# A change to a kernel

A Trainium2 kernel in Tile for eight cores. Each change is traced through the code before it is run; then its result is given, and at the end why.

## The inputs

From the reference program:

~~~python
kernel_name = 'mk_conv_seq_d2_conv_nchw64_06bdce'
~~~

The reference program's inputs, by name, type and shape, before any split over the cores:

~~~text
x: bfloat16 [16, 64, 64, 64]
L0_conv_wq: bfloat16 [64, 64, 1, 1]
L0_conv_q_gamma: bfloat16 [64]
L0_conv_q_beta: bfloat16 [64]
L0_conv_q_mean: bfloat16 [64]
L0_conv_q_var: bfloat16 [64]
L0_conv_wk: bfloat16 [64, 64, 3, 3]
L0_conv_k_gamma: bfloat16 [64]
L0_conv_k_beta: bfloat16 [64]
L0_conv_k_mean: bfloat16 [64]
L0_conv_k_var: bfloat16 [64]
L0_conv_wv: bfloat16 [64, 64, 1, 1]
L0_conv_v_gamma: bfloat16 [64]
L0_conv_v_beta: bfloat16 [64]
L0_conv_v_mean: bfloat16 [64]
L0_conv_v_var: bfloat16 [64]
L0_conv_pos_h: bfloat16 [64, 3, 1]
L0_conv_pos_w: bfloat16 [64, 1, 3]
L0_conv_o_gamma: bfloat16 [64]
L0_conv_o_beta: bfloat16 [64]
L0_conv_o_mean: bfloat16 [64]
L0_conv_o_var: bfloat16 [64]
L1_conv_Wg: bfloat16 [32, 64]
L1_conv_bg: bfloat16 [32]
L1_conv_Wt: bfloat16 [32, 64]
L1_conv_bt: bfloat16 [32]
L1_conv_Wp: bfloat16 [32, 64]
L1_conv_bp: bfloat16 [32]
L1_conv_Ww: bfloat16 [64, 32]
L1_conv_bw: bfloat16 [64]
~~~

## The kernel

This version passes the check below.

~~~python
import ml_dtypes
import numpy as np
import concourse.bass as bass
import concourse.tile as tile
from concourse import mybir
BF = mybir.dt.bfloat16
F32 = mybir.dt.float32
I32 = mybir.dt.int32
ACT = mybir.ActivationFunctionType
ALU = mybir.AluOpType
AX = mybir.AxisListType
EPS = 1e-5
BOUND = 60.0
def input_shard_spec():
    return {"x": (("core_a", "core_b", "hbm"), None, None, None)}
POOL_EARLY = (2, 5)
POOL_LATE = (2, 5, 8, 7, 4)
def _consts():
    ident = np.eye(128, dtype=np.float32)
    p = np.arange(128)
    ih = np.arange(16)
    m16 = ((p[:, None] // 64 == ih[None, :] // 8) & ((p[:, None] % 64) // 8 == ih[None, :] % 8)).astype(np.float32)
    sab = np.zeros((128, 2, 32), np.float32)
    sab[:, 0, :16] = m16
    sab[:, 1, 16:] = m16
    dsel = np.zeros((128, 2), np.float32)
    dsel[32, 0] = 1.0
    dsel[96, 1] = 1.0
    blk = np.zeros((128, 2), np.float32)
    blk[:64, 0] = 1.0
    blk[64:, 1] = 1.0
    ones = np.zeros((128, 128), np.float32)
    ones[0] = 1.0
    return np.concatenate([ident, -ident, sab.reshape(128, 64), dsel, blk, ones], axis=1)
def kernel(tc, ins, outs):
    nc = tc.nc
    out = outs[0]
    g = {k.replace("L0_conv_", "").replace("L1_conv_", ""): v for k, v in ins.items()}
    cst_np = _consts()
    NCST = cst_np.shape[1]
    cst_d = nc.inline_tensor(cst_np.astype(ml_dtypes.bfloat16), name="consts")
    with (
        tc.sbuf_pool(name="cst", bufs=1) as cp,
        tc.sbuf_pool(name="big", bufs=1) as bp,
        tc.sbuf_pool(name="work", bufs=2) as wp,
        tc.sbuf_pool(name="pp", bufs=4) as ppool,
        tc.tile_pool(name="dr", bufs=1, space=bass.MemoryType.DRAM) as dp,
        nc.allow_low_precision(reason="bf16 attention weights"),
    ):
        xd = [bp.tile([128, 64, 64], BF, name=f"xd{i}") for i in range(2)]
        cst = cp.tile([128, NCST], BF, name="cst")
        wk_n = cp.tile([64, 64, 9], BF, name="wk_n")
        wqv_n = cp.tile([64, 2, 64], BF, name="wqv_n")
        par = cp.tile([32, 128], BF, name="par")
        wl = cp.tile([96, 64], BF, name="wl")
        wwn = cp.tile([64, 128], BF, name="wwn")
        prx = cp.tile([32, 128], BF, name="prx")
        warm = cp.tile([1, 8], F32, name="warm")
        nc.vector.memset(par[:], 0.0)
        nc.vector.memset(prx[:], 0.0)
        nc.vector.memset(wwn[:], 0.0)
        nc.vector.memset(warm[:], 0.0)
        nc.scalar.activation(warm[:], warm[:], ACT.Exp)
        names = [n + s for n in "kqvo" for s in ("_var", "_gamma", "_beta", "_mean")]
        def pload(eng, dst, r, src, rep, n):
            eng.dma_start(
                out=dst[r : r + 1, :].rearrange("p (r c) -> p r c", r=rep)[:, :, 0:n],
                in_=src.unsqueeze(0).unsqueeze(0).broadcast_to([1, rep, n]),
            )
        def xload(eng, i, lo, r0, r1):
            s = g["x"][i]
            if lo == 0:
                eng.dma_start(out=xd[i][0:64, r0:r1, :], in_=s[:, r0:r1, :])
            else:
                r1 = min(r1, 63)
                eng.dma_start(out=xd[i][64:128, r0:r1, :], in_=s[:, r0 + 1 : r1 + 1, :])
        nc.sync.dma_start(out=wk_n[:], in_=g["wk"].rearrange("o i a b -> o i (a b)"))
        nc.scalar.dma_start(out=cst[:], in_=cst_d[:, :])
        for i in range(2):
            for lo in range(2):
                xload(nc.sync if lo else nc.scalar, i, lo, 0, 16)
        for k, nm in enumerate(("wq", "wv")):
            (nc.sync if k else nc.scalar).dma_start(out=wqv_n[:, k, :], in_=g[nm].rearrange("o i a b -> o (i a b)"))
        for r, nm in enumerate(names):
            pload(nc.gpsimd if r >= 8 else (nc.sync if r % 2 else nc.scalar), par, r, g[nm][:], 2, 64)
        for k, nm in enumerate(("pos_h", "pos_w")):
            for r in range(2):
                nc.gpsimd.dma_start(out=prx[3 * k : 3 + 3 * k, 64 * r : 64 * r + 64], in_=g[nm].rearrange("c a b -> (a b) c"))
        pload(nc.gpsimd, prx, 6, g["bt"][:], 4, 32)
        pload(nc.gpsimd, prx, 7, g["bw"][:], 2, 64)
        pload(nc.gpsimd, prx, 8, g["bg"][:], 2, 32)
        for i in range(2):
            for lo in range(2):
                xload(nc.sync, i, lo, 16, 32)
        for k, nm in enumerate(("Wt", "Wp", "Wg")):
            nc.sync.dma_start(out=wl[32 * k : 32 * k + 32, :], in_=g[nm][:, :])
        nc.sync.dma_start(out=wwn[:, 0:32], in_=g["Ww"][:, :])
        for i in range(2):
            for lo in range(2):
                xload(nc.sync, i, lo, 32, 64)
        ident = cst[:, 0:128]
        nident = cst[:, 128:256]
        sab = cst[:, 256:320].rearrange("p (a k) -> p a k", a=2)
        dsel = cst[:, 320:322]
        blk = cst[:, 322:324]
        ones = cst[0:1, 324:452]
        wc = cp.tile([128, 8, 64], BF, name="wc")
        wsc = cp.tile([64, 11, 64], BF, name="wsc")
        nc.vector.memset(wc[64:128, 3:8, :], 0.0)
        for i in range(2):
            nc.vector.memset(xd[i][64:128, 63, :], 0.0)
        kE = bp.tile([128, 66, 66], BF, name="kE")
        vE = bp.tile([128, 66, 66], BF, name="vE")
        vO = bp.tile([128, 66, 64], BF, name="vO")
        for t in (kE, vE):
            nc.vector.memset(t[:, 0, :], 0.0)
            nc.vector.memset(t[:, 65, :], 0.0)
            nc.vector.memset(t[:, 1:65, 0:1], 0.0)
            nc.vector.memset(t[:, 1:65, 65:66], 0.0)
        nc.vector.memset(vO[:, 0, :], 0.0)
        nc.vector.memset(vO[:, 65, :], 0.0)
        q = [bp.tile([128, 512], BF, name=f"q{c}") for c in range(8)]
        xm = [bp.tile([128, 512], BF, name=f"xm{c}") for c in range(8)]
        tha = bp.tile([128, 4096], BF, name="tha")
        fia = bp.tile([128, 4096], BF, name="fia")
        gta = bp.tile([128, 32, 2, 64], BF, name="gta")
        ysl = bp.tile([128, 4096], BF, name="ysl")
        wpr = cp.tile([128, 4, 128], BF, name="wpr")
        nc.vector.memset(wpr[:], 0.0)
        nc.vector.memset(gta[:, :, :, 32:64], 0.0)
        nc.vector.memset(gta[:, :, :, 32:33], 1.0)
        th = [tha[:, 512 * c : 512 * c + 512] for c in range(8)]
        fi = [fia[:, 512 * c : 512 * c + 512] for c in range(8)]
        gt = [gta[:, 4 * c : 4 * c + 4] for c in range(8)]
        with tc.psum_pool(name="ps", bufs=1) as psp:
            cnt = {"l0": 0, "f1": 0, "f2": 0, "acc": 0}
            st = {}
            def bank(b, shape, dtype, name):
                return psp.tile(shape, dtype, name=name, tag=f"{name}_{b}", offset=2048 * b)
            def l0t(shape, dtype, name):
                cnt["l0"] += 1
                return bank(cnt["l0"] % 2, shape, dtype, name)
            def mm2(o, w, rhs, start, stop):
                for h in range(2):
                    s = slice(64 * h, 64 * h + 64)
                    nc.tensor.matmul(o[s], w[:, s], rhs, start=start, stop=stop, skip_group_check=True)
            order = [(1, 0), (2, 0), (1, 1), (2, 1), (1, 2), (2, 2), (0, 0), (0, 1), (0, 2)]
            for n, (a, b) in enumerate(order):
                nc.vector.tensor_copy(wsc[:, n, :], wk_n[:, :, 3 * a + b])
            wtp = l0t([128, 8, 64], BF, "wtp")
            for k in range(3):
                nc.tensor.transpose(wtp[:, k, :], wsc[:, 2 * k : 2 * k + 2].rearrange("p a b -> p (a b)"), ident[:64, :64])
            for k in range(3):
                nc.tensor.transpose(wtp[0:64, 3 + k, :], wsc[:, 6 + k, :], ident[:64, :64])
            for k in range(2):
                nc.tensor.transpose(wtp[0:64, 6 + k, :], wqv_n[:, k, :], ident[:64, :64])
            nc.vector.tensor_copy(wc[:, 0:3, :], wtp[:, 0:3, :])
            nc.vector.tensor_copy(wc[0:64, 3:8, :], wtp[0:64, 3:8, :])
            prm = cp.tile([128, 16], F32, name="prm")
            prm2 = cp.tile([128, 32], F32, name="prm2")
            pv4 = prm[:].rearrange("p (n s) -> p n s", s=4)
            inv = cp.tile([128, 4], F32, name="inv")
            bia = cp.tile([128, 4], F32, name="bia")
            half = cp.tile([128, 4], F32, name="half")
            nc.vector.memset(half[:], -0.5)
            def bnw():
                prm_ps = bank(5, [128, 32], BF, "prm_ps")
                nc.tensor.transpose(prm_ps[:], par[:], ident[:32, :32])
                nc.vector.tensor_scalar(inv[:], prm_ps[:, 0:16].rearrange("p (n s) -> p n s", s=4)[:, :, 0], EPS, None, ALU.add)
                nc.vector.tensor_copy(prm[:], prm_ps[:, 0:16])
                nc.gpsimd.tensor_tensor(inv[:], inv[:], half[:], ALU.pow)
                nc.vector.tensor_tensor(inv[:], inv[:], pv4[:, :, 1], ALU.mult)
                nc.vector.tensor_tensor(bia[:], inv[:], pv4[:, :, 3], ALU.mult)
                nc.vector.tensor_tensor(bia[:], pv4[:, :, 2], bia[:], ALU.subtract)
            def bnw2():
                nc.vector.tensor_tensor(inv[:, 2:3], inv[:, 2:3], inv[:, 3:4], ALU.mult)
                nc.vector.tensor_tensor(bia[:, 2:3], bia[:, 2:3], inv[:, 3:4], ALU.mult)
            pos = cp.tile([128, 3, 3], F32, name="pos")
            pos9 = pos[:].rearrange("p a b -> p (a b)")
            def posw():
                px_ps = bank(6, [128, 32], BF, "px_ps")
                nc.tensor.transpose(px_ps[:], prx[:], ident[:32, :32])
                nc.vector.tensor_copy(prm2[:], px_ps[:])
                nc.vector.tensor_tensor(pos[:], prm2[:, 0:3].unsqueeze(2).broadcast_to([128, 3, 3]), prm2[:, 3:6].unsqueeze(1).broadcast_to([128, 3, 3]), ALU.add)
            bth = cp.tile([128, 1], F32, name="bth")
            bwv = cp.tile([128, 1], F32, name="bwv")
            bgc = cp.tile([128, 1], BF, name="bgc")
            wld = cp.tile([96, 2, 64], BF, name="wld")
            wtT, wpT, wgT, wwT = (wpr[:, k, :] for k in range(4))
            def projw():
                nc.vector.tensor_scalar(bth[:], prm2[:, 6:7], 0.5, None, ALU.mult)
                nc.vector.tensor_copy(wld[:], wl[:].unsqueeze(1).broadcast_to([96, 2, 64]))
                nc.vector.tensor_copy(wwn[:, 64:96], wwn[:, 0:32])
                tp = bank(7, [128, 8, 64], BF, "tp")
                tpf = tp[:].rearrange("p a b -> p (a b)")
                nc.tensor.transpose(tpf[:, 0:96], wld[:].rearrange("p r c -> p (r c)"), ident[:96, :96])
                nc.tensor.transpose(tpf[:, 128:192], wwn[:], ident[:64, :64])
                for i in range(2):
                    sl = slice(64 * i, 64 * i + 64)
                    for k in range(2):
                        nc.vector.tensor_scalar(
                            wpr[sl, k, sl].rearrange("p (r d) -> p r d", r=2),
                            tpf[sl, 32 * k : 32 * k + 32].unsqueeze(1).broadcast_to([64, 2, 32]),
                            0.5 if k == 0 else 1.0, None, ALU.mult,
                        )
                    nc.vector.tensor_copy(wpr[sl, 2, 32 * i : 32 * i + 32], tpf[sl, 64:96])
                    nc.vector.tensor_copy(wpr[sl, 3, sl], tpf[sl, 128:192])
                nc.vector.tensor_copy(bgc[:], prm2[:, 8:9])
                bps = bank(6, [128, 1], F32, "bps")
                nc.tensor.matmul(bps[:], wwT, bgc[:], start=True, stop=True)
                nc.vector.tensor_tensor(bwv[:], bps[:], prm2[:, 7:8], ALU.add)
            def convk(c, part):
                r0 = 8 * c
                if part == 0:
                    st["kp"] = l0t([128, 8, 64], F32, "kp")
                kp = st["kp"]
                taps = [(1, 1), (1, 0), (1, 2), (0, 0), (0, 1), (0, 2)]
                for n, (a, b) in list(enumerate(taps))[3 * part : 3 + 3 * part]:
                    widx = b if a == 1 else 3 + b
                    lo = r0 if a == 1 else r0 - 1
                    o0 = max(0, -lo)
                    c0, c1 = (1, 64) if b == 0 else ((0, 63) if b == 2 else (0, 64))
                    for i in range(2):
                        nc.tensor.matmul(
                            kp[64 * i : 64 * i + 64, o0:8, c0:c1], wc[:, widx, :], xd[i][:, lo + o0 : lo + 8, c0 + b - 1 : c1 + b - 1],
                            start=(n == 0), stop=(n == 5), skip_group_check=True,
                        )
            def convk_ev(c, act):
                r0 = 8 * c
                o = kE[:, r0 + 1 : r0 + 9, 1:65]
                if act:
                    nc.scalar.activation(o, st["kp"][:], ACT.Identity, bias=bia[:, 0:1], scale=inv[:, 0:1])
                else:
                    nc.vector.tensor_scalar(o, st["kp"][:], inv[:, 0:1], bia[:, 0:1], ALU.mult, ALU.add)
            def conv1(c, widx, name):
                t = l0t([128, 8, 64], F32, name)
                for i in range(2):
                    nc.tensor.matmul(t[64 * i : 64 * i + 64], wc[:, widx, :], xd[i][:, 8 * c : 8 * c + 8, :], start=True, stop=True, skip_group_check=True)
                return t
            def convq(c):
                qp = conv1(c, 6, "qp")
                nc.scalar.activation(q[c][:].rearrange("p (h w) -> p h w", w=64), qp[:], ACT.Relu, bias=bia[:, 1:2], scale=inv[:, 1:2])
            def convv(c, act):
                r0 = 8 * c
                vp = conv1(c, 7, "vp")
                vd = vE[:, r0 + 1 : r0 + 9, 1:65]
                if act:
                    nc.scalar.activation(vd, vp[:], ACT.Identity, bias=bia[:, 2:3], scale=inv[:, 2:3])
                else:
                    nc.vector.tensor_scalar(vd, vp[:], inv[:, 2:3], bia[:, 2:3], ALU.mult, ALU.add)
                nc.gpsimd.tensor_copy(vO[:, r0 + 1 : r0 + 9, :], vE[:, r0 + 1 : r0 + 9, 1:65])
            def kpos(c):
                r0 = 8 * c
                st["qk", c] = kq = wp.tile([128, 9, 8, 64], BF, name="kq")
                for t in range(9):
                    dy, dx = divmod(t, 3)
                    nc.vector.tensor_scalar(kq[:, t], kE[:, r0 + dy : r0 + dy + 8, dx : dx + 64], 0.0, pos9[:, t : t + 1], ALU.max, ALU.add)
            def qkp(c):
                kq = st["qk", c][:].rearrange("p t h w -> p t (h w)")
                nc.vector.tensor_tensor(kq, kq, q[c][:].unsqueeze(1).broadcast_to([128, 9, 512]), ALU.mult)
            def logits(c):
                kq = st["qk", c]
                lA = l0t([128, 5, 64], F32, "lA")
                lB = l0t([128, 5, 64], F32, "lB")
                for o, t0, t1 in ((lA, 0, 5), (lB, 5, 9)):
                    for b in range(2):
                        for r in range(4):
                            nc.tensor.matmul(
                                o[32 * r : 32 * r + 32, 0 : t1 - t0, :], sab[:, b, :], kq[:, t0:t1, 2 * r + b, :],
                                start=(b == 0), stop=(b == 1), skip_group_check=True, tile_position=(0, 32 * r),
                            )
                st["lg", c] = lA, lB
                mx = wp.tile([128, 2, 64], F32, name="mx")
                nm = wp.tile([128, 64], BF, name="nm")
                nc.vector.tensor_reduce(mx[:, 0, :], lA[:].rearrange("p t n -> p n t"), AX.X, ALU.max)
                nc.vector.tensor_reduce(mx[:, 1, :], lB[:, 0:4].rearrange("p t n -> p n t"), AX.X, ALU.max)
                nc.vector.tensor_tensor(nm[:], mx[:, 0, :], mx[:, 1, :], ALU.max)
                st["nm", c] = nm
            def submax(c):
                lA, lB = st["lg", c]
                nm = st["nm", c]
                for o, n in ((lA, 5), (lB, 4)):
                    mm2(o[:, 0:n], nident, nm[:].unsqueeze(1).broadcast_to([128, n, 64]), False, True)
                P = wp.tile([128, 9, 64], BF, name="P")
                nc.scalar.activation(P[:, 0:5, :], lA[:], ACT.Exp)
                nc.scalar.activation(P[:, 5:9, :], lB[:, 0:4], ACT.Exp)
                st["P", c] = P
            def dens(c):
                P = st["P", c]
                den = st["lg", c][1][:, 4, :]
                for t in range(9):
                    mm2(den, ident, P[:, t, :], t == 0, t == 8)
                rd = wp.tile([128, 64], BF, name="rd")
                nc.vector.reciprocal(rd[:], den)
                nc.vector.tensor_tensor(P[:], P[:], rd[:].unsqueeze(1).broadcast_to([128, 9, 64]), ALU.mult)
                pd = dp.tile([128, 576], BF, name=f"pd{c}")
                nc.sync.dma_start(out=pd[:], in_=P[:].rearrange("p t n -> p (t n)"))
                st["ab", c] = ab = wp.tile([128, 8, 9, 64], BF, name="ab")
                abf = ab[:].rearrange("(g k) s t n -> k g s (t n)", k=8)
                for k in range(8):
                    (nc.gpsimd if c < 1 and k % 2 else nc.sync).dma_start(out=abf[k], in_=pd[:].rearrange("(s g) f -> g s f", g=16))
            def vwin(E, r0, dx, dy0, ndy):
                src, c0 = (vO, 0) if dx == 1 else (vE, dx)
                v = src[:, r0 + dy0 : r0 + dy0 + 8, c0 : c0 + 64]
                rs = v.ap[1][0]
                return bass.AP(v.tensor, v.offset, [list(v.ap[0]), [rs, ndy], [rs, 8], [1, 64]])
            def abv(c, dx, d0, nd):
                a = st["ab", c][:].rearrange("p s (a b) n -> p b a s n", b=3)
                return a[:, dx, d0 : d0 + nd]
            def ptaps(c):
                return POOL_EARLY if c < 2 else POOL_LATE
            def pvp(c):
                pt = ptaps(c)
                for t in pt:
                    dy, dx = divmod(t, 3)
                    w = abv(c, dx, dy, 1)
                    nc.gpsimd.tensor_tensor(w, vwin(None, 8 * c, dx, dy, 1), w, ALU.mult)
                ab = st["ab", c]
                for n, t in enumerate(pt[2:]):
                    o = pt[n % 2]
                    nc.gpsimd.tensor_tensor(ab[:, :, o, :], ab[:, :, o, :], ab[:, :, t, :], ALU.add)
            def pvd(c, dx):
                dys = [dy for dy in range(3) if dy * 3 + dx not in ptaps(c)]
                if not dys:
                    return
                w = abv(c, dx, dys[0], len(dys))
                nc.vector.tensor_tensor(w, vwin(None, 8 * c, dx, dys[0], len(dys)), w, ALU.mult)
            def sig(c, part):
                sord = [t for t in (0, 3, 6, 1, 4, 7, 2, 5, 8) if t not in ptaps(c)] + list(ptaps(c)[:2])
                h = len(sord) // 2
                if part == 0:
                    st["sm"] = l0t([128, 8, 64], F32, "sm")
                for n, t in list(enumerate(sord))[0 if part == 0 else h : h if part == 0 else len(sord)]:
                    mm2(st["sm"], ident, st["ab", c][:, :, t, :], n == 0, n == len(sord) - 1)
            def xout(c):
                xo = xm[c][:].rearrange("p (h w) -> p h w", w=64)
                if c < 2:
                    nc.scalar.activation(xo, st["sm"][:], ACT.Relu, bias=bia[:, 3:4])
                else:
                    nc.vector.tensor_scalar(xo, st["sm"][:], bia[:, 3:4], 0.0, ALU.add, ALU.max)
            def pth(c):
                tps = l0t([128, 512], F32, "tps")
                mm2(tps, wtT, xm[c][:], True, True)
                if c < 2:
                    nc.scalar.activation(th[c], tps[:], ACT.Identity, bias=bth[:])
                else:
                    nc.vector.tensor_scalar(th[c], tps[:], bth[:], None, ALU.add)
            def pfi(c):
                fps = l0t([128, 512], F32, "fps")
                mm2(fps, wpT, xm[c][:], True, True)
                nc.vector.tensor_copy(fi[c], fps[:])
            def pgt(c):
                gp = l0t([128, 4, 2, 32], F32, "gp")
                for m in range(4):
                    mm2(gp[:, m].rearrange("p a b -> p (a b)"), xm[c][:, 128 * m : 128 * m + 128], wgT[:, 0:64], True, True)
                nc.vector.tensor_copy(gt[c][:, :, :, 0:32], gp[:])
            acc = {}
            pend = []
            def qk1(o, j, mt, i):
                s = slice(64 * i, 64 * i + 64)
                nc.tensor.matmul(o, fia[s, 128 * mt : 128 * mt + 128], th[j][s, :], start=True, stop=True)
            def av(u):
                j, mt, ps = u
                for i in range(2):
                    nc.tensor.matmul(
                        acc[j][64 * i : 64 * i + 64, :], gta[:, mt, i, :], ps[i],
                        start=(mt == 0), stop=(mt == 31), skip_group_check=True,
                    )
            def unit(j, mt, wide):
                if j not in acc:
                    acc[j] = bank(2 + (j if j < 3 else (j + 1) % 2), [128, 512], F32, "acc")
                if wide:
                    cnt["f2"] += 1
                    ft = bank(4 + 2 * (cnt["f2"] % 2), [128, 2, 512], F32, "fw")
                    pt = ppool.tile([128, 2, 512], BF, tag="p2", name="pw")
                    for i in range(2):
                        qk1(ft[:, i], j, mt, i)
                    nc.scalar.activation(pt[:], ft[:], ACT.Exp)
                    ps = [pt[:, 0], pt[:, 1]]
                else:
                    fts = []
                    for i in range(2):
                        cnt["f1"] += 1
                        fts.append(bank(5 + cnt["f1"] % 3, [128, 512], F32, "ft"))
                        qk1(fts[i][:], j, mt, i)
                    ps = []
                    for i in range(2):
                        pt = ppool.tile([128, 512], BF, tag=f"p1{i}", name="pt")
                        nc.scalar.activation(pt[:], fts[i][:], ACT.Exp)
                        ps.append(pt[:])
                pend.append((j, mt, ps))
                if len(pend) > 2:
                    av(pend.pop(0))
            def flush():
                while pend:
                    av(pend.pop(0))
            flg = {}
            def guard_sq(c):
                for k, t in enumerate((th, fi)):
                    s = bp.tile([128, 512], BF, name=f"sq{k}_{c}")
                    nc.gpsimd.tensor_tensor(s[:], t[c], t[c], ALU.mult)
                    flg[k, c] = s
            def guard1():
                flg["n"] = nrm = l0t([128, 2, 32, 2], F32, "nrm")
                for c in range(8):
                    for k in range(2):
                        for m in range(4):
                            nc.tensor.matmul(nrm[:, k, 4 * c + m, :], flg[k, c][:, 128 * m : 128 * m + 128], blk, start=True, stop=True)
                flg["x"] = mx4 = cp.tile([128, 2, 2], BF, name="mx4")
                nc.vector.tensor_reduce(mx4[:], nrm[:].rearrange("p k m i -> p k i m"), AX.X, ALU.max)
            def guard2():
                mx4 = flg["x"]
                row = l0t([1, 4, 128], F32, "row")
                for k in range(4):
                    nc.tensor.matmul(row[:, k, :], mx4[:].rearrange("p a b -> p (a b)")[:, k : k + 1], ident, start=True, stop=True)
                r4 = cp.tile([1, 4], F32, name="r4")
                r2 = cp.tile([1, 2], F32, name="r2")
                r1 = cp.tile([1, 1], F32, name="r1")
                flg["b"] = fb = cp.tile([1, 1], BF, name="fb")
                flg["i"] = fli = cp.tile([1, 1], I32, name="fli")
                nc.vector.tensor_reduce(r4[:], row[:], AX.X, ALU.max)
                nc.vector.tensor_tensor(r2[:], r4[:, 0:2], r4[:, 2:4], ALU.mult)
                nc.vector.tensor_scalar(r2[:], r2[:], BOUND * BOUND, None, ALU.is_le)
                nc.vector.tensor_tensor(r1[:], r2[:, 0:1], r2[:, 1:2], ALU.mult)
                nc.vector.tensor_scalar(fli[:], r1[:], -1.0, 1.0, ALU.mult, ALU.add)
                nc.vector.tensor_scalar(fb[:], r1[:], -1.0, 1.0, ALU.mult, ALU.add)
            def guard3():
                bc = l0t([128, 1], F32, "bc")
                nc.tensor.matmul(bc[:], ones, flg["b"][:], start=True, stop=True)
                flg["m"] = msk = cp.tile([128, 1], I32, name="msk")
                nc.vector.tensor_copy(msk[:], bc[:])
                flg["r"] = nc.values_load(flg["i"][0:1, 0:1], min_val=0, max_val=1)
            def slow():
                fs = [bank(b, [128, 512], F32, f"sf{b}") for b in range(2)]
                mxs = cp.tile([128, 2, 4], F32, name="mxs")
                mxa = cp.tile([128, 2, 4], F32, name="mxa")
                mxr = cp.tile([128, 2, 4], BF, name="mxr")
                ngr = cp.tile([1, 512], BF, name="ngr")
                psl = cp.tile([128, 512], BF, name="psl")
                thj = cp.tile([128, 512], BF, name="thj")
                fch = cp.tile([128, 512], BF, name="fch")
                gch = cp.tile([128, 4, 2, 64], BF, name="gch")
                yac = cp.tile([128, 512], F32, name="yac")
                gflat = gta[:].rearrange("p m i d -> p (m i d)")
                with tc.If(flg["r"] > 0):
                    with tc.For_i(0, 8) as j:
                        nc.vector.tensor_copy(thj[:], tha[:, bass.ds(j * 512, 512)])
                        nc.vector.memset(mxa[:], -3.0e38)
                        nc.vector.memset(yac[:], 0.0)
                        with tc.For_i(0, 8) as c:
                            nc.vector.tensor_copy(fch[:], fia[:, bass.ds(c * 512, 512)])
                            for i in range(2):
                                s = slice(64 * i, 64 * i + 64)
                                for nb in range(4):
                                    f = fs[nb % 2]
                                    nc.tensor.matmul(f[:], thj[s, 128 * nb : 128 * nb + 128], fch[s, :], start=True, stop=True)
                                    nc.vector.tensor_reduce(mxs[:, i, nb : nb + 1], f[:], AX.X, ALU.max)
                            nc.vector.tensor_tensor(mxa[:], mxa[:], mxs[:], ALU.max)
                        nc.vector.tensor_copy(mxr[:], mxa[:])
                        with tc.For_i(0, 8) as c:
                            nc.vector.tensor_copy(fch[:], fia[:, bass.ds(c * 512, 512)])
                            nc.vector.tensor_copy(gch[:].rearrange("p m i d -> p (m i d)"), gflat[:, bass.ds(c * 512, 512)])
                            for i in range(2):
                                s = slice(64 * i, 64 * i + 64)
                                for nb in range(4):
                                    nc.tensor.matmul(fs[0][0:1, 128 * nb : 128 * nb + 128], mxr[:, i, nb : nb + 1], nident, start=True, stop=True)
                                nc.vector.tensor_copy(ngr[:], fs[0][0:1, :])
                                for m in range(4):
                                    nc.tensor.matmul(fs[0][:], fch[s, 128 * m : 128 * m + 128], thj[s, :], start=True, stop=False)
                                    nc.tensor.matmul(fs[0][:], ones, ngr[:], start=False, stop=True)
                                    nc.scalar.activation(psl[:], fs[0][:], ACT.Exp)
                                    nc.tensor.matmul(fs[1][s, :], gch[:, m, i, :], psl[:], start=(m == 0), stop=(m == 3), skip_group_check=True)
                            nc.vector.tensor_tensor(yac[:], yac[:], fs[1][:], ALU.add)
                        nc.vector.tensor_copy(ysl[:, bass.ds(j * 512, 512)], yac[:])
            def epi_pieces(j):
                s_ = {}
                def e1():
                    s_["Y"] = bp.tile([128, 512], BF, name=f"Y{j}")
                    nc.vector.tensor_copy(s_["Y"][:], acc[j][:])
                def e2():
                    Y = s_["Y"]
                    nc.vector.copy_predicated(Y[:], flg["m"][:].broadcast_to([128, 512]), ysl[:, 512 * j : 512 * j + 512])
                    dps = l0t([128, 4, 2], F32, "dps")
                    wps = l0t([128, 4, 128], F32, "wps")
                    for m in range(4):
                        nc.tensor.matmul(dps[:, m, :], Y[:, 128 * m : 128 * m + 128], dsel, start=True, stop=True)
                        nc.tensor.matmul(wps[:, m, :], Y[:, 128 * m : 128 * m + 128], wwT, start=True, stop=True)
                    rec = wp.tile([128, 4, 2], F32, name="rec")
                    nc.vector.reciprocal(rec[:], dps[:])
                    s_["yT"] = yT = wp.tile([128, 4, 2, 64], BF, name="yT")
                    nc.vector.tensor_tensor(yT[:], wps[:].rearrange("p m (i o) -> p m i o", i=2), rec[:].unsqueeze(3).broadcast_to([128, 4, 2, 64]), ALU.mult)
                def e3():
                    yT = s_["yT"]
                    fin = l0t([128, 512], F32, "fin")
                    nc.tensor.matmul(fin[:], ident, xm[j][:], start=True, stop=False)
                    for m in range(4):
                        nc.tensor.matmul(fin[:, 128 * m : 128 * m + 128], yT[:, m].rearrange("p i o -> p (i o)"), ident, start=False, stop=(m == 3))
                    yo = wp.tile([128, 512], BF, name="yo")
                    nc.vector.tensor_scalar(yo[:], fin[:], bwv[:, 0:1], None, ALU.add)
                    every = wp.tile([128, 8, 512], BF, name="every")
                    with tc.collective(replica_groups=[list(range(8))], shared_outs=[every[:]], sems=1) as cc:
                        (recv,) = cc.sems
                        cc.remote_dma_broadcast_einops(every[:], yo[:], remote_sem=recv, repeat="R p f -> S p R f")
                        cc.wait_inc(recv, 16, acquire=[every[:]])
                    nc.sync.dma_start(
                        out=out.rearrange("(r i) c h w -> (i c) r (h w)", i=2)[:, :, 512 * j : 512 * j + 512], in_=every[:]
                    )
                return [e1, e2, e3]
            E = mybir.EngineType
            with tc.manual_schedule(engines={E.PE, E.Activation, E.DVE, E.Pool}):
                queue = []
                def u():
                    if queue:
                        j, mt = queue.pop(0)
                        unit(j, mt, False)
                convk(0, 0)
                convk(0, 1)
                kp0 = st["kp"]
                convk(1, 0)
                kp1 = st["kp"]
                convk(1, 1)
                bnw()
                st["kp"] = kp0
                convk_ev(0, True)
                st["kp"] = kp1
                convk_ev(1, False)
                bnw2()
                posw()
                kpos(0)
                convq(0)
                convv(0, True)
                qkp(0)
                convq(1)
                convv(1, True)
                convk(2, 0)
                convk(2, 1)
                convk_ev(2, True)
                logits(0)
                submax(0)
                dens(0)
                kpos(1)
                convq(2)
                convv(2, True)
                projw()
                qkp(1)
                for n in range(0, 8):
                    cv, lo, pv = n + 3, n + 1, n
                    hc, hl, hp = (0 <= z < 8 for z in (cv, lo, pv))
                    early = cv <= 4
                    u()
                    if n > 1:
                        pvp(pv)
                    if hl and lo > 1:
                        kpos(lo)
                    if hc:
                        convk(cv, 0)
                        convk(cv, 1)
                        convk_ev(cv, early)
                    u()
                    if hc:
                        convq(cv)
                    u()
                    if hl and lo > 1:
                        qkp(lo)
                    if hc:
                        convv(cv, early)
                    u()
                    if n <= 1:
                        pvp(pv)
                    u()
                    if hl:
                        logits(lo)
                    if n > 1:
                        pvd(pv, 0)
                    u()
                    if hl:
                        submax(lo)
                    if n > 1:
                        pvd(pv, 1)
                        pvd(pv, 2)
                    u()
                    if hl:
                        dens(lo)
                    if n <= 1:
                        for dx in range(3):
                            pvd(pv, dx)
                    u()
                    if hp:
                        sig(pv, 0)
                    u()
                    if hp:
                        sig(pv, 1)
                        xout(pv)
                    u()
                    if hp:
                        pth(pv)
                    u()
                    if hp:
                        pfi(pv)
                    u()
                    if hp:
                        pgt(pv)
                    u()
                    if hp:
                        js = range(min(pv, 2) + 1)
                        for j in js:
                            for c in ([pv] if j < pv or pv > 2 else range(pv + 1)):
                                queue += [(j, 4 * c + m) for m in range(4)]
                while queue:
                    u()
                flush()
                eps = [epi_pieces(j) for j in range(3)]
                for e in (eps[2], eps[0], eps[1]):
                    e.pop(0)()
                nc.gpsimd.memset(ysl[:], 0.0)
                for c in range(8):
                    guard_sq(c)
                todo = []
                step = 0
                for j in range(3, 8):
                    for mt in range(32):
                        unit(j, mt, True)
                        step += 1
                        if step in (26, 30, 34):
                            (guard1, guard2, guard3)[(step - 26) // 4]()
                        if step == 44:
                            slow()
                            todo = eps[0] + eps[1] + eps[2] + todo
                        if step >= 44 and step % 2 and todo:
                            todo.pop(0)()
                    if j < 7:
                        ep = epi_pieces(j)
                        if step < 44:
                            ep.pop(0)()
                        todo += ep
                flush()
                for e in epi_pieces(7):
                    todo.append(e)
                while todo:
                    todo.pop(0)()
~~~

## The check

Each version is built for the chip and then run in the instruction-level simulator with its race detector on. The run must end, and the outputs must be finite and agree with the reference within bounds. A version can fail by a data race, a semaphore race, a deadlock, NaN or inf, wrong values, a read of memory that it has not written, or a refusal by the build. The simulator fills memory that was never written with NaN and refuses most reads of bytes that still belong to an earlier tile. Tile gives a tile its slot at its first write; tiles of one tag take their slots in the order in which the code first writes them, while other ready work may be reordered; a deadlock over slots is found when the kernel is built.

## Change 1, to the kernel above

~~~diff
--- before.py
+++ after.py
@@ -348,7 +348,10 @@
             def pfi(c):
                 fps = l0t([128, 512], F32, "fps")
                 mm2(fps, wpT, xm[c][:], True, True)
-                nc.vector.tensor_copy(fi[c], fps[:])
+                if c < 1:
+                    nc.scalar.activation(fi[c], fps[:], ACT.Copy)
+                else:
+                    nc.vector.tensor_copy(fi[c], fps[:])
             def pgt(c):
                 gp = l0t([128, 4, 2, 32], F32, "gp")
                 for m in range(4):
@@ -532,65 +535,50 @@
                 qkp(0)
                 convq(1)
                 convv(1, True)
-                convk(2, 0)
-                convk(2, 1)
-                convk_ev(2, True)
-                logits(0)
-                submax(0)
-                dens(0)
-                kpos(1)
-                convq(2)
-                convv(2, True)
-                projw()
-                qkp(1)
-                for n in range(0, 8):
-                    cv, lo, pv = n + 3, n + 1, n
-                    hc, hl, hp = (0 <= z < 8 for z in (cv, lo, pv))
+                for n in range(-1, 8):
+                    cv, lo, pv, kq = n + 3, n + 1, n, n + 2
+                    hc, hl, hp, hk = (0 <= z < 8 for z in (cv, lo, pv, kq))
                     early = cv <= 4
                     u()
-                    if n > 1:
+                    if hp:
                         pvp(pv)
-                    if hl and lo > 1:
-                        kpos(lo)
-                    if hc:
+                    if n == -1:
                         convk(cv, 0)
                         convk(cv, 1)
                         convk_ev(cv, early)
+                    if hl:
+                        logits(lo)
+                    u()
+                    if hl:
+                        submax(lo)
+                    u()
+                    if hc and n >= 0:
+                        convk(cv, 0)
+                        convk(cv, 1)
+                        convk_ev(cv, early)
+                    u()
+                    if hl:
+                        dens(lo)
+                    if hp:
+                        for dx in range(3):
+                            pvd(pv, dx)
                     u()
                     if hc:
                         convq(cv)
                     u()
-                    if hl and lo > 1:
-                        qkp(lo)
                     if hc:
                         convv(cv, early)
                     u()
-                    if n <= 1:
-                        pvp(pv)
-                    u()
-                    if hl:
-                        logits(lo)
-                    if n > 1:
-                        pvd(pv, 0)
-                    u()
-                    if hl:
-                        submax(lo)
-                    if n > 1:
-                        pvd(pv, 1)
-                        pvd(pv, 2)
-                    u()
-                    if hl:
-                        dens(lo)
-                    if n <= 1:
-                        for dx in range(3):
-                            pvd(pv, dx)
-                    u()
+                    if n == 0:
+                        kpos(kq)
                     if hp:
                         sig(pv, 0)
                     u()
                     if hp:
                         sig(pv, 1)
                         xout(pv)
+                    if hk and n != 0:
+                        kpos(kq)
                     u()
                     if hp:
                         pth(pv)
@@ -600,6 +588,10 @@
                     u()
                     if hp:
                         pgt(pv)
+                    if hk:
+                        qkp(kq)
+                    if n == -1:
+                        projw()
                     u()
                     if hp:
                         js = range(min(pv, 2) + 1)
~~~

### Trace

1. Hunks in order.
 - `pfi`: for c = 0 the copy of `fps` (PSUM, fp32) to `fi[0]` (SBUF, bf16) moves from DVE to ScalarE.
 - Pre-loop block: `convk(2)`, `logits(0)`, `submax(0)`, `dens(0)`, `kpos(1)`, `convq(2)`, `convv(2)`, `projw()`, `qkp(1)` leave. The loop starts at n = -1 and gains `kq = n + 2` and `hk`. `pvp` and `logits` go to the top, `convk` between `submax` and `dens`, and all `pvd` after `dens`. Touched: banks 0/1, tags kq, P, ab, nm, mx, rd.
 - `kpos(kq)` goes before `sig` at n = 0 and after `xout` otherwise.
 - `qkp(kq)` follows `pgt`; `projw()` runs at the end of n = -1 (banks 7 and 6).

2. `pfi`. `nc.scalar.activation(fi[c], fps[:], ACT.Copy)`: the Trainium skill states that ScalarE reads PSUM in any dtype, and the output is bf16 in SBUF, where no 4-byte write rule applies. The shapes are [128,512] on both sides. Readers of `fia` (`qk1`, `guard_sq`, `slow`) come after in code order, and Tile adds the cross-engine wait. Legal, same values.

3. Does the loop still cover every chunk once?
 - `convk(cv)`: n = -1 gives cv = 2 through `if n == -1`; n = 0..4 gives 3..7 through `if hc and n >= 0`; n = 5 gives cv = 8 and `hc` is false. Chunks 0 and 1 stay ahead of the loop.
 - `convq`/`convv`: 2..7 under `hc`, with 0 and 1 before.
 - `logits`/`submax`/`dens`: lo = 0..7 for n = -1..6.
 - `kpos`/`qkp`: kq = 1..7 for n = -1..5. At n = 0 the first `kpos` branch runs and `hk and n != 0` blocks the second. Chunk 0 stays before the loop.
 - `pvp`, `pvd`, `sig`, `xout`, `pth`, `pfi`, `pgt`: pv = 0..7; at n = -1 `hp` is false, so pv = -1 indexes nothing.
 
 Each runs exactly once. The new loop variable `kq` is not a free variable of any helper: `kpos`, `qkp` and `logits` assign their own.

4. Is kE written before `kpos` reads it? `kpos(c)` reads kE rows 8c..8c+9; `convk_ev(c)` writes 8c+1..8c+8, so `kpos(c)` needs chunks c-1, c and c+1.
 - n = -1: `kpos(1)` reads rows 8..17; row 17 comes from `convk_ev(2)`, earlier in the same trip.
 - n = 0: `kpos(2)` reads rows 16..25; row 25 comes from `convk_ev(3)`, which the code places after `submax(1)` and before the early `kpos`.
 - n = 5: `kpos(7)` reads rows 56..65; row 65 is the memset row.
 
 `qkp(n+2)` needs `q[n+2]`: q[1] is written before the loop, q[2] by `convq(2)` at n = -1, q[7] at n = 4 for `qkp(7)` at n = 5. `logits(lo)` at trip n uses the product from trip n-1. All written first.

5. Slots of tag kq (2). `kpos(n+2)` takes the slot of chunk n. Its last reader is `logits(n)` in trip n-1. At n = 0, chunk 2 takes the slot of chunk 0, read by `logits(0)` at n = -1. No later instruction on an in-order engine holds it, so there is no slot cycle.

6. Banks 0 and 1 alternate by `cnt["l0"]`. The suspicion: moving `convk` between `submax` and `dens` puts a tile on a bank still needed, since `den = st["lg", c][1][:, 4, :]` lives in lB.
 Counting: wtp 1, kp(0) 0, kp(1) 1, qp(0) 0, vp(0) 1, qp(1) 0, vp(1) 1.
 - n = -1: kp(2) bank 0, evacuated by `convk_ev` before `logits`; lA bank 1, lB bank 0. `dens(0)` finishes in bank 0; qp(2) takes bank 1 after the Exp of lA, vp(2) bank 0 after the reciprocal.
 - n = 0: lA 1, lB 0; kp(3) takes bank 1, where lA's last access is the Exp in `submax(1)`. `dens(1)` writes bank 0, still lB. qp(3) bank 0 comes after the reciprocal, vp(3) bank 1 after `convk_ev(3)`, then sm 0, tps 1, fps 0, gp 1.
 - n = 1: lA 0, lB 1, kp(4) 0, qp 1, vp 0, sm 1, tps 0, fps 1, gp 0.
 - n = 6: no conv; lA, lB, `dens(7)` ends, then sm takes lA's bank.
 
 Exactly one l0 tile lies between `logits` and `dens`, so lB is never displaced. Had there been two, PE would have waited on its own later `dens`.

7. Is `sm` displaced between `sig(pv,0)` and `sig(pv,1)`? Only `u()` sits there, and `unit(j, mt, False)` uses banks 5..7 and acc banks 2..4. `kpos` has no PSUM tile. Closed by the bank numbers.

8. Does starting a new group clobber one in flight? `dens` with `t == 0` clears the has_written bits of lB's bank; by the Trainium skill that covers the whole 2 KiB bank in the written quadrants. lB columns 0:4 take no further matmul after `submax`, and the clear leaves data alone. kp's start is in the other bank.

9. Attention tiles. `dens(lo)` at trip n allocates ab(n+1) in the slot of ab(n-1), last read by `sig(n-1,1)` in trip n-1. `pvp(n)` and `pvd(n)` read ab(n), filled by `dens(n)` in trip n-1. At n = 0, ab(0) comes from n = -1, partly through Pool DMAs (`c < 1 and k % 2`), emitted before `pvp(0)`. P, nm, mx and rd have two slots and end within a trip, apart from P's store to DRAM; none needs a third copy held by later code.

10. vE/vO. `pvp(n)` and `pvd(n)` read rows 8n..8n+9, so they need `convv(n+1)`, issued in trip n-2 or before the loop: chunk 1 for n = 0, chunk 2 (n = -1) for n = 1. Pool writes taps 2, 5 (early) or 2, 5, 8, 7, 4 (late); `pvd` uses the others: late dx = 0 takes dy 0..2, dx = 1 takes dy 0, dx = 2 returns. Those slices are disjoint.

11. Can engine orders cross under the manual schedule? For n = 0, PE: logits, submax, convk, dens, convq, convv, sig. DVE: max reductions, reciprocal and P scaling, `pvd(0)`, `kpos(2)`. ACT: Exp of submax, `convk_ev(3)`, relu of q, v, xout. Pool: `pvp(0)`, then the vO copy. Each wait points to an instruction earlier in code order, including `pvd(0)` on ab(0) from the previous trip. No cycle forms.

12. `projw()` at n = -1: it needs `prm2` from `posw()`, which precedes the loop. Banks 7 and 6 are free of `unit` tiles, because the queue is first filled at the end of n = 0. `wpr`, `bth` and `bwv` are complete before `pth(0)`. Closed.

13. Queue. Every (j, mt) entry is appended after `pgt(pv)`, in rising mt per j, and leftovers drain in `while queue`. A different number of `u()` calls only shifts when units run. Totals of `l0` and `f1` tiles are unchanged, so the later phases see the same banks.

14. Weighing: no fault found. The riskiest new access is kp taking a bank between `submax` and `dens`; the single l0 tile there lands on lA's bank, finished by `nc.scalar.activation(P[:, 0:5, :], lA[:], ACT.Exp)`. The forecast is a pass, with the remaining doubt in the build's handling of the new order.

Verdict before the run: it passes the check (chance of passing: 90 in 100).

### Result

The version passed the check.

## Why change 1 passed

A near version deadlocked:

~~~text
concourse.bass_interp.DeadlockException: Deadlock detected!
Tile kp_454 (needed by I-455, InstMatmult from kernel.py::224) is waiting for a slot of tag 'kp_1' of pool 'ps' (bufs=1); live tiles on the bytes of that tag's free slots: lA_431.
If tiles on the same bytes must be live at the same time, give one of them other bytes, for example with offset= or a larger ring window.
Core 0, ins I-456, InstMatmult from kernel.py::224 deadlocked waiting for instruction I-455, InstMatmult from kernel.py::224 to start in instruction I-456
Core 0, ins I-457, InstMatmult from kernel.py::224 deadlocked waiting for instruction I-456, InstMatmult from kernel.py::224 to start in instruction I-457
[cut]
~~~

From that version to this one:

~~~diff
--- before.py
+++ after.py
@@ -550,4 +550,7 @@
                         logits(lo)
                     u()
+                    if hl:
+                        submax(lo)
+                    u()
                     if hc and n >= 0:
                         convk(cv, 0)
@@ -556,14 +559,11 @@
                     u()
                     if hl:
-                        submax(lo)
+                        dens(lo)
+                    if hp:
+                        for dx in range(3):
+                            pvd(pv, dx)
                     u()
                     if hc:
                         convq(cv)
-                    u()
-                    if hl:
-                        dens(lo)
-                    if hp:
-                        for dx in range(3):
-                            pvd(pv, dx)
                     u()
                     if hc:
~~~

Banks 0 and 1 are shared by every `l0t` tile, alternating through `cnt["l0"] % 2`, with one slot per tag. The easiest break is a conv tile first written while lA or lB is still wanted by a later PE instruction. In trip n = 0, lA is in bank 1, lB in bank 0, and the next tile, kp(3), in bank 1. This version issues `submax(lo)` before `convk(cv, 0)`, so lA's last reader, `nc.scalar.activation(P[:, 0:5, :], lA[:], ACT.Exp)`, does not depend on kp.

The near version issues `convk` first. Its message fits: a kp tile waits for a slot of tag `kp_1` while the live tile is `lA_431`. The Exp that frees lA follows the `mm2` calls in `submax`, which stand behind the kp matmuls on PE. The message prints the kp matmuls queued behind I-455; the rest of the cycle is read from the code.

The move of `dens(lo)` ahead of `convq(cv)` matters as well. In the near order qp would take bank 0 while `den`, a slice of lB, is still to be written: likely a second cycle there, not run. The deciding rule comes from the code and the message: an in-order PE must not meet a tile whose slot is freed only through its own later instruction.

On a chip. No chip run of this version is shown, and a pass in the simulator leaves that open.

The trace in hindsight. The forecast was right. Step 6 decided it: its count puts kp(3) in bank 1 at n = 0 on top of lA, the same tag and tile as in the near version's message, and it cites the Exp that frees lA.

One statement in step 6 is false: "Exactly one l0 tile lies between `logits` and `dens`". That holds for n = 0 to 4; for n = -1 the kp tile precedes `logits`, and for n = 5 and 6 no kp is made, so the number is zero. lB stays undisturbed either way.

Step 11 lists only n = 0 and generalises; the pass settles its question of a cycle. The other bank, row and trip numbers recount correctly.

To carry over. When a software-pipelined loop is reordered over alternating PSUM banks, recount the tile sequence and check that the last reader of a bank's old tile depends on no PE instruction placed after the new tile's first matmul.
